# Consolidating the semaphore protocol of the fp32-split GNN kernel: one store semaphore for both layers with a starting credit, and fewer cross-engine waits around `res`, `xt`, `acc` and `ps_epi`

A Trainium2 kernel in raw Bass, reviewed for correctness before it was run.

## The reference

~~~python
import numpy as np
import jax
import jax.numpy as jnp
def _softmax(x, axis=-1):
    return jax.nn.softmax(x, axis=axis)
def _gelu(x):
    return jax.nn.gelu(x, approximate=True)
def _silu(x):
    return jax.nn.silu(x)
def _sigmoid(x):
    return jax.nn.sigmoid(x)
def _layernorm(x, axis=-1, eps=1e-05):
    m = jnp.mean(x, axis=axis, keepdims=True)
    v = jnp.var(x, axis=axis, keepdims=True)
    return (x - m) / jnp.sqrt(v + eps)
def _scatter_add(tgt, idx, src, axis=0):
    return tgt.at[idx].add(src)
def _segment_sum(src, seg, n):
    return jax.ops.segment_sum(src, seg, n)
kernel_name = 'mk_adj_resnorm_d2_adj_r2_35a902'
def setup_inputs(seed: int=0):
    np.random.seed(seed)
    _w = jnp.asarray
    def _rec_inputs():
        import jax
        import jax.numpy as jnp
        _gk = jax.random.key(seed)
        x = 7.22e-05 + 1 * jax.random.normal(jax.random.fold_in(_gk, 1), (4096, 256), jnp.float32)
        _w = (1.0 + jnp.arange(4096, dtype=jnp.float32)) ** (-0.5)
        _w = _w / _w.mean()
        _pij = jnp.clip(0.00390625 * _w[:, None] * _w[None, :], 0.0, 1.0)
        _a = jax.random.uniform(jax.random.fold_in(_gk, 2), (4096, 4096)) < _pij
        _a = jnp.logical_or(_a, jnp.eye(4096, dtype=bool))
        _af = _a.astype(jnp.float32)
        _af = _af * jax.random.uniform(jax.random.fold_in(_gk, 3), (4096, 4096), jnp.float32, 0.05, 1)
        adj = _af
        return (x, adj)
    x, adj = _rec_inputs()
    def _L0_gnn_setup():
        import jax, jax.numpy as jnp
        import numpy as np
        N = 8192
        F_IN = 256
        F_OUT = 256
        key = jax.random.key(seed)
        k = jax.random.split(key, 6)
        h = jax.random.normal(k[0], (N, F_IN), dtype=jnp.float32)
        adj = jax.random.uniform(k[1], (N, N), dtype=jnp.float32)
        W_neigh = jax.random.normal(k[2], (F_OUT, F_IN), dtype=jnp.float32) * (1.0 / np.sqrt(F_IN))
        b_neigh = jax.random.normal(k[3], (F_OUT,), dtype=jnp.float32) * 0.01
        W_self = jax.random.normal(k[4], (F_OUT, F_IN), dtype=jnp.float32) * (1.0 / np.sqrt(F_IN))
        b_self = jax.random.normal(k[5], (F_OUT,), dtype=jnp.float32) * 0.01
        return {'h': h, 'adj': adj, 'W_neigh': W_neigh, 'b_neigh': b_neigh, 'W_self': W_self, 'b_self': b_self}
    _L0_gnn_all = _L0_gnn_setup()
    _L0_gnn_in = {k: v for k, v in _L0_gnn_all.items() if k in ('W_neigh', 'b_neigh', 'W_self', 'b_self')}
    del _L0_gnn_all
    def _L1_gnn_setup():
        import jax, jax.numpy as jnp
        import numpy as np
        N = 4096
        DIN = 256
        DOUT = 256
        key = jax.random.key(seed)
        k1, k2, k3 = jax.random.split(key, 3)
        x = jax.random.normal(k1, (N, DIN), dtype=jnp.float32)
        adj = jax.random.uniform(k2, (N, N), dtype=jnp.float32)
        W = jax.random.normal(k3, (DIN, DOUT), dtype=jnp.float32) * (1.0 / np.sqrt(DIN))
        b = jnp.zeros((DOUT,), dtype=jnp.float32)
        return {'x': x, 'adj': adj, 'W': W, 'b': b}
    _L1_gnn_all = _L1_gnn_setup()
    _L1_gnn_in = {k: v for k, v in _L1_gnn_all.items() if k in ('W', 'b')}
    del _L1_gnn_all
    return {'x': x, 'adj': adj, 'L0_gnn_W_neigh': _L0_gnn_in['W_neigh'], 'L0_gnn_b_neigh': _L0_gnn_in['b_neigh'], 'L0_gnn_W_self': _L0_gnn_in['W_self'], 'L0_gnn_b_self': _L0_gnn_in['b_self'], 'L1_gnn_W': _L1_gnn_in['W'], 'L1_gnn_b': _L1_gnn_in['b']}
def reference(x, adj, L0_gnn_W_neigh, L0_gnn_b_neigh, L0_gnn_W_self, L0_gnn_b_self, L1_gnn_W, L1_gnn_b):
    import jax
    import jax.numpy as jnp
    def _L0_gnn_ref(h, adj, W_neigh, b_neigh, W_self, b_self):
        import jax, jax.numpy as jnp
        import numpy as np
        N = 8192
        F_IN = 256
        F_OUT = 256
        deg = jnp.sum(adj, axis=1, keepdims=True) + 1e-05
        adj_norm = adj / deg
        h_neigh = adj_norm @ h
        out = h_neigh @ W_neigh.T + b_neigh + h @ W_self.T + b_self
        return jax.nn.relu(out)
    def _L1_gnn_ref(x, adj, W, b):
        import jax, jax.numpy as jnp
        import numpy as np
        N = 4096
        DIN = 256
        DOUT = 256
        rowsum = adj.sum(axis=1)
        d_inv_sqrt = jnp.where(rowsum > 0, rowsum ** (-0.5), 0.0)
        normalized_adj = d_inv_sqrt[:, None] * adj * d_inv_sqrt[None, :]
        support = normalized_adj @ x
        out = support @ W + b
        return jax.nn.relu(out)
    x = _layernorm(x + _L0_gnn_ref(x, adj, L0_gnn_W_neigh, L0_gnn_b_neigh, L0_gnn_W_self, L0_gnn_b_self), axis=-1)
    x = _layernorm(x + _L1_gnn_ref(x, adj, L1_gnn_W, L1_gnn_b), axis=-1)
    return x
_drawn_inputs = setup_inputs
def setup_inputs(seed=0):
    import zlib
    import numpy as np
    out = dict(_drawn_inputs(seed))
    spreads = {'L1_gnn_b': (0.0, 0.1)}
    factors = {'L0_gnn_b_neigh': 8.0, 'L0_gnn_b_self': 8.0}
    for name, (base, spread) in spreads.items():
        noise = np.random.default_rng([zlib.crc32(name.encode()), seed]).standard_normal(out[name].shape)
        drawn = base * np.exp(spread * noise) if base else spread * noise
        out[name] = jnp.asarray(drawn.astype(out[name].dtype))
    for name, factor in factors.items():
        out[name] = (out[name] * factor).astype(out[name].dtype)
    return out
~~~

## The kernel before

This version passed the check below.

~~~python
import numpy as np
import concourse.bass as bass
from concourse import mybir
from contextlib import ExitStack
N = 4096
F = 256
P = 128
FH = F // P
JT = N // P
IB = 512
NB = N // IB
TB = IB // P
UJ = 2
NU = JT // UJ
UW = UJ * IB
RING = 4
XC = 4
NXC = JT // XC
ZOWN = JT - TB
EPS_DEG = 1e-5
EPS_NORM = 1e-5
TINY = 1e-35
def build(nc, x_nat, xt_in, adj_in, wn_in, bn_in, ws_in, bs_in, w1_in, b1_in, out):
    f32 = mybir.dt.float32
    f32r = mybir.dt.float32r
    ALU = mybir.AluOpType
    ACT = mybir.ActivationFunctionType
    ctx = ExitStack()
    with ctx:
        def sb(name, shape, dt=f32):
            return ctx.enter_context(nc.sbuf_tensor(name, shape, dt))
        def sem(name):
            return ctx.enter_context(nc.semaphore(name))
        x1_dram = nc.dram_tensor("x1_scratch", [NB, TB, P, F], f32, kind="Internal").ap()
        xs = sb("xs", [P, JT, 2, F], f32r)
        zs = sb("zs", [P, ZOWN, 2, F], f32r)
        raw = sb("raw", [P, RING, UW])
        hi = sb("hi", [P, RING, UW], f32r)
        lo = sb("lo", [P, RING, UW], f32r)
        acc = sb("acc", [P, 2, UW])
        st_hi = sb("st_hi", [P, FH, IB], f32r)
        st_lo = sb("st_lo", [P, FH, IB], f32r)
        xt = sb("xt_sb", [P, FH, IB])
        wn = sb("wn_sb", [P, 2, FH, F], f32r)
        ws = sb("ws_sb", [P, FH, F])
        w1_hi, w1_lo = xs[:, TB], xs[:, TB + 1]
        res = sb("res", [P, TB, F])
        tt = sb("tt", [P, TB, F])
        bias0 = sb("bias0", [P, F])
        bias1 = sb("bias1", [P, F])
        bias_s = sb("bias_s", [P, F])
        ones = sb("ones", [P, 1])
        root_in = sb("root_in", [P, 2 * TB])
        root = sb("root", [P, 2 * TB])
        inv_root = sb("inv_root", [P, 2 * TB])
        newton = sb("newton", [P, 2 * TB])
        rs = root_in[:, TB:2 * TB]
        rstd = inv_root[:, 0:TB]
        pos = sb("pos", [P, TB])
        rdeg = sb("rdeg", [P, TB])
        d_all = sb("d_all", [P, JT])
        d_cur = sb("d_cur", [P, TB])
        stats = sb("stats", [P, TB, 6])
        mv = sb("mv", [P, TB, 2])
        nmr = sb("nmr", [P, TB])
        ps_main = [ctx.enter_context(nc.psum_tensor(f"ps_main{i}", [P, FH, IB], f32)) for i in range(2)]
        ps_epi = ctx.enter_context(nc.psum_tensor("ps_epi", [P, TB, 2 * F], f32))
        raw_full = [sem(f"raw_full{s}") for s in range(RING)]
        x_full = [sem(f"x_full{s}") for s in range(2)]
        wn_full, w1_full, ws_full, bias_full = sem("wn_full"), sem("w1_full"), sem("ws_full"), sem("bias_full")
        xt_full, res_full = sem("xt_full"), sem("res_full")
        x1_stored, out_stored = sem("x1_stored"), sem("out_stored")
        ones_set = sem("ones_set")
        xh_ready, xl_ready = sem("xh_ready"), sem("xl_ready")
        wh_ready, wl_ready = sem("wh_ready"), sem("wl_ready")
        h_ready, l_ready, acc_done = sem("h_ready"), sem("l_ready"), sem("acc_done")
        unit_done = sem("unit_done")
        sth_ready, stl_ready = sem("sth_ready"), sem("stl_ready")
        rs_summed, rs_copied = sem("rs_summed"), sem("rs_copied")
        self_done, tile_done, tile_read = sem("self_done"), sem("tile_done"), sem("tile_read")
        res_used = sem("res_used")
        root_ready, root_taken = sem("root_ready"), sem("root_taken")
        norm_ready = sem("norm_ready")
        d_ready = sem("d_ready")
        x1_ready, zh_ready, z_ready = sem("x1_ready"), sem("zh_ready"), sem("z_ready")
        dve_chain = sem("dve_chain")
        block = ctx.enter_context(nc.Block())
        def slot(u):
            return u % RING
        def is_last(e):
            return isinstance(e, int) and e == NB - 1
        def z_tile(t, e):
            if is_last(e):
                return xs[:, t:t + 1]
            return zs[:, bass.ds(e * TB + t, 1)]
        def moving_weight(layer, part, k):
            if layer == 0:
                return wn[:, part, k, :]
            return (w1_lo if part else w1_hi)[:, k, :]
        def stationary(layer, part, jt, f):
            if layer == 0:
                return xs[:, jt, part, f * P:(f + 1) * P]
            src = zs[:, jt] if jt < ZOWN else xs[:, jt - ZOWN]
            return src[:, part, f * P:(f + 1) * P]
        def layers(eng, one_block, last_epilogue):
            for layer in range(2):
                one_block(layer, 0, 0, None if layer == 0 else (0, NB - 1))
                with eng.Fori(1, NB - 1, 2) as b:
                    one_block(layer, b, 1, (layer, b - 1))
                    one_block(layer, b + 1, 0, (layer, b))
                one_block(layer, NB - 1, 1, (layer, NB - 2))
            last_epilogue((1, NB - 1))
        @block.sync
        def _(sp):
            def load_x(c):
                if c >= 2:
                    sp.wait_ge(xl_ready, c - 1)
                dst = (res, tt)[c % 2]
                sp.dma_start(dst[:, :, :], x_nat[c]).then_inc(x_full[c % 2], 16)
            def one_block(layer, b, parity, epi):
                g0 = b * NU + layer * NB * NU
                for u in range(NU):
                    if not (epi is None and u < RING):
                        sp.wait_ge(l_ready, g0 + (u - RING + 1))
                        if layer == 0:
                            sp.wait_ge(acc_done, g0 + (u - RING + 1))
                        elif epi[0] == 0 and u == 0:
                            sp.wait_ge(acc_done, NB * NU)
                    sp.dma_start(raw[:, slot(u), :], adj_in[b, u]).then_inc(raw_full[slot(u)], 16)
                    if epi is None:
                        if u % 2 == 0:
                            load_x(u // 2)
                        if u == 3:
                            sp.dma_start(xt[:, :, 0:F], wn_in).then_inc(wn_full, 16)
                            sp.dma_start(ws[:, :, :], ws_in).then_inc(ws_full, 16)
                            for dst, src in ((bias0, bn_in), (bias_s, bs_in), (bias1, b1_in)):
                                sp.dma_start(dst[:, :], src.rearrange("(a n) -> a n", a=1).to_broadcast([P, F]))\
                                  .then_inc(bias_full, 16)
                    elif u == 2:
                        load_epilogue(*epi)
                    elif u == 9 and epi[0] == 0 and is_last(epi[1]):
                        sp.wait_ge(self_done, NB)
                        sp.dma_start(xt[:, :, 0:F], w1_in).then_inc(w1_full, 16)
            def load_epilogue(layer, e):
                if layer == 0:
                    sp.wait_ge(wl_ready, 1)
                    sp.wait_ge(self_done, e)
                    sp.dma_start(xt[:, :, :], xt_in[e]).then_inc(xt_full, 16)
                    sp.wait_ge(xl_ready, NXC)
                if layer == 1:
                    sp.wait_ge(x1_stored, NB * 16)
                sp.wait_ge(res_used, e + layer * NB)
                rows = x_nat[e] if layer == 0 else x1_dram[e].rearrange("t p f -> p t f")
                sp.dma_start(res[:, :, :], rows).then_inc(res_full, 16)
            def last_epilogue(epi):
                load_epilogue(*epi)
                sp.wait_ge(out_stored, NB * 16)
            layers(sp, one_block, last_epilogue)
        @block.gpsimd
        def _(pool):
            pool.memset(ones[:, :], 1.0).then_inc(ones_set, 1)
        @block.scalar
        def _(act):
            def epilogue(layer, e, v):
                n = e + layer * NB
                if v == 3:
                    act.wait_ge(unit_done, (n + 1) * NU)
                    ps = ps_main[parity_of[0]]
                    act.activation(st_hi[:, :, :], ps[:, :, :], ACT.Copy).then_inc(sth_ready, 1)
                if v == 10:
                    act.wait_ge(root_ready, n + 1)
                    m = 2 * TB if layer == 0 else TB
                    act.activation(root[:, 0:m], root_in[:, 0:m], ACT.Sqrt).then_inc(root_taken, 1)
                if v == 12:
                    act.wait_ge(norm_ready, n + 1)
                    for t in range(TB):
                        act.activation(tt[:, t, :], tt[:, t, :], ACT.Identity, bias=nmr[:, t:t + 1],
                                       scale=rstd[:, t:t + 1]).then_inc(x1_ready, 1)
                    act.wait_ge(x1_ready, (n + 1) * TB)
                    if layer == 0:
                        for t in range(TB):
                            act.activation(z_tile(t, e)[:, 0, 0, :], tt[:, t, :], ACT.Copy,
                                           scale=d_cur[:, t:t + 1]).then_inc(zh_ready, 1)
                        act.dma_start(x1_dram[e].rearrange("t p f -> p t f"), tt[:, :, :]).then_inc(x1_stored, 16)
                    else:
                        act.dma_start(out[e].rearrange("t p f -> p t f"), tt[:, :, :]).then_inc(out_stored, 16)
            parity_of = [0]
            def one_block(layer, b, parity, epi):
                parity_of[0] = 1 - parity
                g0 = b * NU + layer * NB * NU
                k0 = b * (NU // RING) + layer * NB * (NU // RING)
                for u in range(NU):
                    if epi is None:
                        if u % 2 == 0:
                            c = u // 2
                            act.wait_ge(x_full[c % 2], 16 * (c // 2 + 1))
                            act.activation(xs[:, c * XC:(c + 1) * XC, 0, :], (res, tt)[c % 2][:, :, :],
                                           ACT.Copy).then_inc(xh_ready, 1)
                        if u == 5:
                            act.wait_ge(wn_full, 16)
                            act.activation(wn[:, 0], xt[:, :, 0:F], ACT.Copy).then_inc(wh_ready, 1)
                    else:
                        epilogue(*epi, u)
                        if epi[0] == 0 and is_last(epi[1]) and u == 11:
                            act.wait_ge(w1_full, 16)
                            act.activation(w1_hi, xt[:, :, 0:F], ACT.Copy).then_inc(wh_ready, 1)
                    act.wait_ge(raw_full[slot(u)], (k0 + (u // RING + 1)) * 16)
                    if not (epi is None and u < RING):
                        act.wait_ge(unit_done, g0 + (u - RING + 1))
                    act.activation(hi[:, slot(u), :], raw[:, slot(u), :], ACT.Copy).then_inc(h_ready, 1)
            def last_epilogue(epi):
                parity_of[0] = 1
                for v in range(NU):
                    epilogue(*epi, v)
            layers(act, one_block, last_epilogue)
        LINKS = (3 + 3 * TB - 1 + 5, 1 + 2 * TB - 1 + 5)
        @block.vector
        def _(dve):
            parity_of = [0]
            links = [0, 0]
            def link(ins):
                links[0] += 1
                ins.then_inc(dve_chain, 1)
                dve.wait_ge(dve_chain, links[1] + links[0])
            def epilogue(layer, e, v):
                n = e + layer * NB
                if v == 0:
                    links[0] = 0
                links[1] = e * LINKS[layer] + (NB * LINKS[0] if layer else 0)
                if v == 3:
                    dve.wait_ge(sth_ready, n + 1)
                    ps = ps_main[parity_of[0]]
                    dve.tensor_tensor(st_lo[:, :, :], ps[:, :, :], st_hi[:, :, :].bitcast(f32),
                                      ALU.subtract).then_inc(stl_ready, 1)
                if v == 4 and layer == 0:
                    dve.wait_ge(rs_summed, e + 1)
                    link(dve.tensor_copy(rs, ps_epi[:, TB - 1, 0:TB]))
                    link(dve.tensor_scalar(rdeg[:, :], rs, EPS_DEG, None, ALU.add))
                    link(dve.reciprocal(rdeg[:, :], rdeg[:, :]))
                    dve.tensor_scalar(pos[:, :], rs, 0.0, None, ALU.is_gt).then_inc(rs_copied, 1)
                    dve.tensor_scalar(rs, rs, TINY, None, ALU.max)
                if v == 4 and layer == 1:
                    link(dve.tensor_copy(d_cur[:, :], d_all[:, bass.ds(e * TB, TB)]))
                if 5 <= v < 5 + TB:
                    t = v - 5
                    dve.wait_ge(tile_done, n * TB + (t + 1))
                    if t == 0:
                        dve.wait_ge(x1_stored, NB * 16 if layer else e * 16)
                        if layer == 1:
                            dve.wait_ge(out_stored, e * 16)
                    row, prod = tt[:, t, :], ps_epi[:, t]
                    if layer == 0:
                        link(dve.scalar_tensor_tensor(out=row, in0=prod[:, 0:F], scalar=rdeg[:, t:t + 1],
                                                      in1=bias0[:, :], op0=ALU.mult, op1=ALU.add))
                        dve.tensor_tensor(row, prod[:, F:2 * F], row, ALU.add).then_inc(tile_read, 1)
                        dve.wait_ge(tile_read, n * TB + (t + 1))
                    else:
                        dve.scalar_tensor_tensor(out=row, in0=prod[:, 0:F], scalar=d_cur[:, t:t + 1],
                                                 in1=bias1[:, :], op0=ALU.mult, op1=ALU.add)\
                           .then_inc(tile_read, 1)
                        dve.wait_ge(tile_read, n * TB + (t + 1))
                    if t == 0:
                        dve.wait_ge(res_full, (n + 1) * 16)
                    ins = dve.scalar_tensor_tensor(out=row, in0=row, scalar=0.0, in1=res[:, t, :],
                                                   op0=ALU.max, op1=ALU.add)
                    if t == TB - 1:
                        ins.then_inc(res_used, 1)
                        dve.wait_ge(res_used, n + 1)
                    else:
                        link(ins)
                    link(dve.bn_stats(stats[:, t, :], row))
                if v == 9:
                    for t in range(TB):
                        last = dve.bn_aggr(mv[:, t, :], stats[:, t, :])
                    link(last)
                    dve.tensor_scalar(root_in[:, 0:TB], mv[:, :, 1], EPS_NORM, None, ALU.add)\
                       .then_inc(root_ready, 1)
                if v == 10:
                    m = 2 * TB if layer == 0 else TB
                    dve.wait_ge(root_taken, n + 1)
                    r, q, a = inv_root[:, 0:m], newton[:, 0:m], root_in[:, 0:m]
                    link(dve.reciprocal(r, root[:, 0:m]))
                    link(dve.scalar_tensor_tensor(out=q, in0=a, scalar=-0.5, in1=r, op0=ALU.mult, op1=ALU.mult))
                    link(dve.tensor_tensor(q, q, r, ALU.mult))
                    link(dve.scalar_tensor_tensor(out=r, in0=q, scalar=1.5, in1=r, op0=ALU.add, op1=ALU.mult))
                    if layer == 0:
                        r_sum = inv_root[:, TB:2 * TB]
                        dve.tensor_tensor(d_cur[:, :], r_sum, pos[:, :], ALU.mult).then_inc(d_ready, 1)
                        dve.tensor_tensor(d_all[:, bass.ds(e * TB, TB)], r_sum, pos[:, :], ALU.mult)
                    dve.scalar_tensor_tensor(out=nmr[:, :], in0=mv[:, :, 0], scalar=-1.0, in1=rstd,
                                             op0=ALU.mult, op1=ALU.mult).then_inc(norm_ready, 1)
                if v == 13 and layer == 0:
                    for t in range(TB):
                        dve.wait_ge(zh_ready, n * TB + (t + 1))
                        z = z_tile(t, e)
                        dve.scalar_tensor_tensor(out=z[:, 0, 1, :], in0=tt[:, t, :], scalar=d_cur[:, t:t + 1],
                                                 in1=z[:, 0, 0, :].bitcast(f32), op0=ALU.mult,
                                                 op1=ALU.subtract).then_inc(z_ready, 1)
            def one_block(layer, b, parity, epi):
                parity_of[0] = 1 - parity
                g0 = b * NU + layer * NB * NU
                for u in range(NU):
                    if epi is None:
                        if u % 2 == 0:
                            c = u // 2
                            dve.wait_ge(xh_ready, c + 1)
                            at = slice(c * XC, (c + 1) * XC)
                            dve.tensor_tensor(xs[:, at, 1, :], (res, tt)[c % 2][:, :, :],
                                              xs[:, at, 0, :].bitcast(f32), ALU.subtract).then_inc(xl_ready, 1)
                        if u == 5:
                            dve.wait_ge(wh_ready, 1)
                            dve.tensor_tensor(wn[:, 1], xt[:, :, 0:F], wn[:, 0].bitcast(f32),
                                              ALU.subtract).then_inc(wl_ready, 1)
                        if u == 7:
                            dve.wait_ge(bias_full, 48)
                            dve.tensor_tensor(bias0[:, :], bias0[:, :], bias_s[:, :], ALU.add)
                    else:
                        epilogue(*epi, u)
                        if epi[0] == 0 and is_last(epi[1]) and u == 11:
                            dve.wait_ge(wh_ready, 2)
                            dve.tensor_tensor(w1_lo, xt[:, :, 0:F], w1_hi.bitcast(f32),
                                              ALU.subtract).then_inc(wl_ready, 1)
                    dve.wait_ge(h_ready, g0 + (u + 1))
                    dve.tensor_tensor(lo[:, slot(u), :], raw[:, slot(u), :], hi[:, slot(u), :].bitcast(f32),
                                      ALU.subtract).then_inc(l_ready, 1)
                    if layer == 0:
                        a = acc[:, parity, :]
                        if u == 0:
                            if epi is not None:
                                dve.wait_ge(rs_summed, b - 1)
                            dve.tensor_copy(a, raw[:, slot(u), :]).then_inc(acc_done, 1)
                        else:
                            dve.wait_ge(acc_done, g0 + u)
                            dve.tensor_tensor(a, a, raw[:, slot(u), :], ALU.add).then_inc(acc_done, 1)
            def last_epilogue(epi):
                parity_of[0] = 1
                for v in range(NU):
                    epilogue(*epi, v)
            layers(dve, one_block, last_epilogue)
        @block.tensor
        def _(pe):
            def epilogue(layer, e, u):
                n = e + layer * NB
                par = parity_of[0]
                if u == 0 and layer == 0:
                    pe.wait_ge(acc_done, (e + 1) * NU)
                    pe.wait_ge(ones_set, 1)
                    pe.wait_ge(tile_read, e * TB)
                    for t in range(TB):
                        for q in range(UJ):
                            at = q * IB + t * P
                            last = pe.matmul(ps_epi[:, TB - 1, t:t + 1], acc[:, par, at:at + P], ones[:, :],
                                             start=(q == 0), stop=(q == UJ - 1))
                    last.then_inc(rs_summed, 1)
                if 1 <= u < 1 + TB:
                    t = u - 1
                    if t == 0:
                        pe.wait_ge(stl_ready, n + 1)
                        if layer == 1:
                            pe.wait_ge(wl_ready, 2)
                            pe.wait_ge(tile_read, n * TB)
                        else:
                            pe.wait_ge(wl_ready, 1)
                            pe.wait_ge(ws_full, 16)
                            pe.wait_ge(xt_full, (e + 1) * 16)
                    if t == TB - 1 and layer == 0:
                        pe.wait_ge(rs_copied, e + 1)
                    rows = slice(t * P, (t + 1) * P)
                    if layer == 0:
                        for k in range(FH):
                            last = pe.matmul(ps_epi[:, t, F:2 * F], xt[:, k, rows], ws[:, k, :],
                                             start=(k == 0), stop=(k == FH - 1))
                        if t == TB - 1:
                            last.then_inc(self_done, 1)
                    passes = [(st_hi, 0), (st_hi, 1), (st_lo, 0)]
                    for k in range(FH):
                        for q, (st, part) in enumerate(passes):
                            last = pe.matmul(ps_epi[:, t, 0:F], st[:, k, rows], moving_weight(layer, part, k),
                                             start=(k == 0 and q == 0), stop=(k == FH - 1 and q == 2))
                    last.then_inc(tile_done, 1)
            parity_of = [0]
            def one_block(layer, b, parity, epi):
                parity_of[0] = 1 - parity
                g0 = b * NU + layer * NB * NU
                ps = ps_main[parity]
                for u in range(NU):
                    if epi is None and u % 2 == 0:
                        pe.wait_ge(xl_ready, u // 2 + 1)
                    if layer == 1 and epi[0] == 0:
                        pe.wait_ge(z_ready, UJ * (u + 1))
                    pe.wait_ge(l_ready, g0 + (u + 1))
                    for q in range(UJ):
                        jt = u * UJ + q
                        cols = slice(q * IB, (q + 1) * IB)
                        for f in range(FH):
                            for i, (part, mov) in enumerate(((0, hi), (0, lo), (1, hi))):
                                last = pe.matmul(ps[:, f, :], stationary(layer, part, jt, f), mov[:, slot(u), cols],
                                                 start=(jt == 0 and i == 0), stop=(jt == JT - 1 and i == 2))
                    last.then_inc(unit_done, 1)
                    if epi is not None:
                        epilogue(*epi, u)
            def last_epilogue(epi):
                parity_of[0] = 1
                for u in range(NU):
                    epilogue(*epi, u)
            layers(pe, one_block, last_epilogue)
def kernel(x, adj, L0_gnn_W_neigh, L0_gnn_b_neigh, L0_gnn_W_self, L0_gnn_b_self, L1_gnn_W, L1_gnn_b):
    import concourse.bacc as bacc
    from concourse.bass_utils import run_bass_kernel_spmd
    as_np = np.asarray
    x, adj = as_np(x), as_np(adj)
    def contraction_rows(w):
        return np.ascontiguousarray(w.reshape(FH, P, F).transpose(1, 0, 2))
    arrays = {
        "x_nat": np.ascontiguousarray(x.reshape(NB, TB, P, F).transpose(0, 2, 1, 3)),
        "xt": np.ascontiguousarray(x.T.reshape(FH, P, NB, IB).transpose(2, 1, 0, 3)),
        "adj_t": np.ascontiguousarray(adj.T.reshape(NU, UJ, P, NB, IB).transpose(3, 0, 2, 1, 4))
                   .reshape(NB, NU, P, UW),
        "wn": contraction_rows(as_np(L0_gnn_W_neigh).T),
        "bn": as_np(L0_gnn_b_neigh),
        "ws": contraction_rows(as_np(L0_gnn_W_self).T),
        "bs": as_np(L0_gnn_b_self),
        "w1": contraction_rows(as_np(L1_gnn_W)),
        "b1": as_np(L1_gnn_b),
    }
    nc = bacc.Bacc("TRN2", target_bir_lowering=False, num_devices=1)
    args = [nc.dram_tensor(name, a.shape, mybir.dt.from_np(a.dtype), kind="ExternalInput").ap()
            for name, a in arrays.items()]
    out = nc.dram_tensor("out", (NB, TB, P, F), mybir.dt.float32, kind="ExternalOutput").ap()
    build(nc, *args, out)
    r = run_bass_kernel_spmd(nc, [arrays], core_ids=[0])
    return r.results[0]["out"].reshape(N, F)
~~~

## The change

The change thins out the kernel's hand-written synchronisation. The two store semaphores become one, `tt_stored`, which GpSimd opens with a credit of 16 so that epilogue `n` always waits for `(n + 1) * 16`. Waits on `res_used`, `self_done`, `rs_summed` and `tile_read` are dropped where another wait on the same path already gives the order. The last residual add joins the `dve_chain` links, and `LINKS` is recounted to match.

~~~diff
--- before.py
+++ after.py
@@ -49,8 +49,9 @@
         bias0 = sb("bias0", [P, F])
         bias1 = sb("bias1", [P, F])
         bias_s = sb("bias_s", [P, F])
         ones = sb("ones", [P, 1])
+        free_mark = sb("free_mark", [P, 1])
         root_in = sb("root_in", [P, 2 * TB])
         root = sb("root", [P, 2 * TB])
         inv_root = sb("inv_root", [P, 2 * TB])
         newton = sb("newton", [P, 2 * TB])
@@ -68,18 +69,17 @@
         raw_full = [sem(f"raw_full{s}") for s in range(RING)]
         x_full = [sem(f"x_full{s}") for s in range(2)]
         wn_full, w1_full, ws_full, bias_full = sem("wn_full"), sem("w1_full"), sem("ws_full"), sem("bias_full")
         xt_full, res_full = sem("xt_full"), sem("res_full")
-        x1_stored, out_stored = sem("x1_stored"), sem("out_stored")
+        tt_stored = sem("tt_stored")
         ones_set = sem("ones_set")
         xh_ready, xl_ready = sem("xh_ready"), sem("xl_ready")
         wh_ready, wl_ready = sem("wh_ready"), sem("wl_ready")
         h_ready, l_ready, acc_done = sem("h_ready"), sem("l_ready"), sem("acc_done")
         unit_done = sem("unit_done")
         sth_ready, stl_ready = sem("sth_ready"), sem("stl_ready")
         rs_summed, rs_copied = sem("rs_summed"), sem("rs_copied")
         self_done, tile_done, tile_read = sem("self_done"), sem("tile_done"), sem("tile_read")
-        res_used = sem("res_used")
         root_ready, root_taken = sem("root_ready"), sem("root_taken")
         norm_ready = sem("norm_ready")
         d_ready = sem("d_ready")
         x1_ready, zh_ready, z_ready = sem("x1_ready"), sem("zh_ready"), sem("z_ready")
@@ -143,23 +143,22 @@
                         sp.dma_start(xt[:, :, 0:F], w1_in).then_inc(w1_full, 16)
             def load_epilogue(layer, e):
                 if layer == 0:
                     sp.wait_ge(wl_ready, 1)
-                    sp.wait_ge(self_done, e)
                     sp.dma_start(xt[:, :, :], xt_in[e]).then_inc(xt_full, 16)
                     sp.wait_ge(xl_ready, NXC)
                 if layer == 1:
-                    sp.wait_ge(x1_stored, NB * 16)
-                sp.wait_ge(res_used, e + layer * NB)
+                    sp.wait_ge(tt_stored, (NB + 1) * 16)
                 rows = x_nat[e] if layer == 0 else x1_dram[e].rearrange("t p f -> p t f")
                 sp.dma_start(res[:, :, :], rows).then_inc(res_full, 16)
             def last_epilogue(epi):
                 load_epilogue(*epi)
-                sp.wait_ge(out_stored, NB * 16)
+                sp.wait_ge(tt_stored, (2 * NB + 1) * 16)
             layers(sp, one_block, last_epilogue)
         @block.gpsimd
         def _(pool):
             pool.memset(ones[:, :], 1.0).then_inc(ones_set, 1)
+            pool.memset(free_mark[:, :], 0.0).then_inc(tt_stored, 16)
         @block.scalar
         def _(act):
             def epilogue(layer, e, v):
                 n = e + layer * NB
@@ -180,11 +179,11 @@
                     if layer == 0:
                         for t in range(TB):
                             act.activation(z_tile(t, e)[:, 0, 0, :], tt[:, t, :], ACT.Copy,
                                            scale=d_cur[:, t:t + 1]).then_inc(zh_ready, 1)
-                        act.dma_start(x1_dram[e].rearrange("t p f -> p t f"), tt[:, :, :]).then_inc(x1_stored, 16)
+                        act.dma_start(x1_dram[e].rearrange("t p f -> p t f"), tt[:, :, :]).then_inc(tt_stored, 16)
                     else:
-                        act.dma_start(out[e].rearrange("t p f -> p t f"), tt[:, :, :]).then_inc(out_stored, 16)
+                        act.dma_start(out[e].rearrange("t p f -> p t f"), tt[:, :, :]).then_inc(tt_stored, 16)
             parity_of = [0]
             def one_block(layer, b, parity, epi):
                 parity_of[0] = 1 - parity
                 g0 = b * NU + layer * NB * NU
@@ -212,9 +211,9 @@
                 parity_of[0] = 1
                 for v in range(NU):
                     epilogue(*epi, v)
             layers(act, one_block, last_epilogue)
-        LINKS = (3 + 3 * TB - 1 + 5, 1 + 2 * TB - 1 + 5)
+        LINKS = (3 + 3 * TB + 5, 1 + 2 * TB + 5)
         @block.vector
         def _(dve):
             parity_of = [0]
             links = [0, 0]
@@ -244,11 +243,9 @@
                 if 5 <= v < 5 + TB:
                     t = v - 5
                     dve.wait_ge(tile_done, n * TB + (t + 1))
                     if t == 0:
-                        dve.wait_ge(x1_stored, NB * 16 if layer else e * 16)
-                        if layer == 1:
-                            dve.wait_ge(out_stored, e * 16)
+                        dve.wait_ge(tt_stored, (n + 1) * 16)
                     row, prod = tt[:, t, :], ps_epi[:, t]
                     if layer == 0:
                         link(dve.scalar_tensor_tensor(out=row, in0=prod[:, 0:F], scalar=rdeg[:, t:t + 1],
                                                       in1=bias0[:, :], op0=ALU.mult, op1=ALU.add))
@@ -260,15 +257,10 @@
                            .then_inc(tile_read, 1)
                         dve.wait_ge(tile_read, n * TB + (t + 1))
                     if t == 0:
                         dve.wait_ge(res_full, (n + 1) * 16)
-                    ins = dve.scalar_tensor_tensor(out=row, in0=row, scalar=0.0, in1=res[:, t, :],
-                                                   op0=ALU.max, op1=ALU.add)
-                    if t == TB - 1:
-                        ins.then_inc(res_used, 1)
-                        dve.wait_ge(res_used, n + 1)
-                    else:
-                        link(ins)
+                    link(dve.scalar_tensor_tensor(out=row, in0=row, scalar=0.0, in1=res[:, t, :],
+                                                  op0=ALU.max, op1=ALU.add))
                     link(dve.bn_stats(stats[:, t, :], row))
                 if v == 9:
                     for t in range(TB):
                         last = dve.bn_aggr(mv[:, t, :], stats[:, t, :])
@@ -325,10 +317,8 @@
                                       ALU.subtract).then_inc(l_ready, 1)
                     if layer == 0:
                         a = acc[:, parity, :]
                         if u == 0:
-                            if epi is not None:
-                                dve.wait_ge(rs_summed, b - 1)
                             dve.tensor_copy(a, raw[:, slot(u), :]).then_inc(acc_done, 1)
                         else:
                             dve.wait_ge(acc_done, g0 + u)
                             dve.tensor_tensor(a, a, raw[:, slot(u), :], ALU.add).then_inc(acc_done, 1)
@@ -344,9 +334,8 @@
                 par = parity_of[0]
                 if u == 0 and layer == 0:
                     pe.wait_ge(acc_done, (e + 1) * NU)
                     pe.wait_ge(ones_set, 1)
-                    pe.wait_ge(tile_read, e * TB)
                     for t in range(TB):
                         for q in range(UJ):
                             at = q * IB + t * P
                             last = pe.matmul(ps_epi[:, TB - 1, t:t + 1], acc[:, par, at:at + P], ones[:, :],
@@ -357,9 +346,8 @@
                     if t == 0:
                         pe.wait_ge(stl_ready, n + 1)
                         if layer == 1:
                             pe.wait_ge(wl_ready, 2)
-                            pe.wait_ge(tile_read, n * TB)
                         else:
                             pe.wait_ge(wl_ready, 1)
                             pe.wait_ge(ws_full, 16)
                             pe.wait_ge(xt_full, (e + 1) * 16)
~~~

## The check

The check is the build for the chip, then a run in the instruction-level simulator with its race detector on. The run must end, and the outputs must be finite and agree with the reference within bounds. The ways it can end:

A. it passes
B. a data race: two accesses to the same memory (SBUF, PSUM or DRAM) that nothing orders, a PSUM bank conflict among them
C. a semaphore race: a wait that different increments can meet, or an increment or clear that is not ordered with a wait and can change what the wait sees
D. deadlock or hang: instructions wait on each other for ever, whether the build finds the cycle, the simulator stops, or the run times out
E. NaN or inf turns up in an output or on the way
F. wrong values: finite, but they differ from the reference by more than the check allows
G. a read of memory that was never written or still holds another tile's data, or an access out of bounds
H. the build refuses the kernel: no space, an operand or instruction that the hardware rules do not allow, or a check of the builder such as low-precision accumulation
I. the chip stops the program with an error

## The review, before the run

The arithmetic and layouts do not change, so the review covers each removed wait and the merged semaphore. NU is 16, RING 4, TB 4 and NB 8.

**`res` reload without `res_used`.** SP loads `res` at `u == 2` of block b. By then it has waited `l_ready >= g0 - 1`, so DVE has finished unit 14 of block b-1.
- DVE reads `res` at v = 5..8 of that block. Each read is now a `link(...)`, whose wait DVE passes before any later `lo` write.
- The chain is therefore read, `dve_chain` wait, `lo`, `l_ready`, SP.
- For `last_epilogue`, SP's last ring wait is `g0 + 12`, which is unit 11 of block 7 and also lies after v = 8.
- The first load, over x staging, keeps `xl_ready, NXC`.

**`xt` reload without `self_done, e`.** PE reads `xt` for epilogue e-1 during block e, u = 1..4.
- At v = 8 of block e, DVE waits for the fourth `tile_done`. A later matmul than the last self matmul carries that increment, and PE completes matmuls in order.
- The `l_ready` wait at block e+1, u = 2 covers unit 14, so the reload is ordered.
- The w1 load still waits `self_done, NB`.

**`acc` reuse without `rs_summed, b - 1`.** `acc[:, parity]` at block b was last read by PE for e = b-2, during block b-1. DVE already waits `rs_summed, e + 1` = b-1 at v = 4 of block b-1, earlier in its own stream.

**`ps_epi` without the two `tile_read` waits.**
- Each t is exactly one 2 KiB bank. The row-sum matmuls write bank 3.
- In layer 0, PE waits `acc_done, (e + 1) * NU`. DVE posts that at unit 15 of block e, after its `tile_read` wait at v = 8 of the same block.
- In layer 1, `stl_ready, n + 1` comes from DVE v = 3 of the current epilogue, after every read of the previous one. This holds for `last_epilogue` too.
- `rs_copied` still guards bank 3 between the row-sum copy and tile 3.

**`tt_stored` counts.**
- There is one credit of 16 plus 16 stores of 16, for a final 17 * 16 = 272. SP waits `(2 * NB + 1) * 16` = 272.
- The x1 reload waits `(NB + 1) * 16` = 144, the credit plus all eight layer-0 stores.
- DVE waits `(n + 1) * 16` before overwriting `tt`, the credit plus stores 0..n-1.
- Store n is issued only after DVE passed that wait and `norm_ready` and `x1_ready` followed. Stores never overlap, so no partial count from a later DMA can fill an earlier wait.
- At n = 0 only the memset can supply the 16. It is therefore ordered before store 0, and each threshold has one possible set of increments.

**`LINKS`.**
- Layer 0 has 3 at v = 4, 3 per tile, 1 at v = 9 and 4 at v = 10, which is 3 + 12 + 5 = 20.
- Layer 1 has 1 + 8 + 5 = 14.
- Both match the new tuple, so the base `e * LINKS[layer]` holds across the `Fori` trips.

**Hang.** The only new dependency is DVE on an unconditional GpSimd memset that waits for nothing. No reference to `x1_stored`, `out_stored` or `res_used` remains.

**Space and uninitialised reads.** Large tensors take 209,920 bytes per partition and small ones well under 1 KiB, against about 212,992 usable. `free_mark` is written and never read.

**Numerics.** The operations and operands are the same. The final residual add differs only in the semaphore it signals.

**Least trusted place.** This is `pool.memset(free_mark[:, :], 0.0).then_inc(tt_stored, 16)`. A compute instruction adds 16 to a semaphore that DMAs also raise. The Trainium skill's overview describes compute increments as 1, and its DMA page (DMA: Bandwidth & Descriptors) advises a dedicated semaphore that is 0 at first DMA use. A builder or detector that enforced this would object. The order itself is sound: memset, DVE wait, `norm_ready`, ACT, first store.

Chances: A 76, B 6, C 6, D 3, E 1, F 1, G 1, H 5, I 1.

Forecast: A

## The result

The version passed the check.

## Why

The change removes waits and merges two semaphores without changing any operand. It holds because every removed order is still implied by a wait that remains. None of the slips described below was run.

**`tt` and `tt_stored`.** GpSimd's `pool.memset(free_mark[:, :], 0.0).then_inc(tt_stored, 16)` supplies the first 16. DVE then waits `dve.wait_ge(tt_stored, (n + 1) * 16)`, which is the credit plus stores 0 to n-1.
- Store n is issued only after DVE has passed that wait, through `norm_ready` and `x1_ready`. Two stores are therefore never in flight together, and no partial count can fill an earlier threshold.
- The sixteen stores and the credit make 272, which is what SP's last wait asks for.
- With `n * 16`, DVE could overwrite `tt` while store n-1 was still reading it. Without the credit, the first epilogue would wait for a store that depends on that same epilogue.

**`LINKS`.** The residual add now always calls `link`, so a layer-0 epilogue makes 3 + 12 + 5 = 20 links and a layer-1 epilogue makes 1 + 8 + 5 = 14. The new tuple gives both numbers. With the old 19, the first link of epilogue 1 would wait for 20, a value epilogue 0 had already reached. The following DVE instruction would then read its predecessor's result unordered.

**`res` and `xt`.** SP reloads both at `u == 2`, after `l_ready >= g0 - 1`, so unit 14 of the previous block has finished.
- DVE's last `res` read is at v = 8 of that block. Its `dve_chain` wait is passed before the `lo` write of unit 8.
- At the same v, DVE waits for the fourth `tile_done`, which follows PE's last read of `xt`. This step relies on matmuls completing in program order, as the Trainium skill states in "TensorE: Matmul & The Clock Gate".
- In `last_epilogue`, SP's latest ring wait is `g0 + 12`, which covers unit 11. This is where the margin is smallest. With RING = 8, for which SBUF has no room here, the same wait would cover only unit 7, and the final `res` load would no longer be ordered after the read at v = 8.

**`acc`.** The removed wait in block b asked for `rs_summed` at b-1. DVE had already waited for `e + 1` = b-1 at v = 4 of block b-1, so for b >= 2 the removed line was an exact repeat; at b = 1 it asked for 0.

**`ps_epi`.** Each t occupies one bank.
- For the row sums, `pe.wait_ge(acc_done, (e + 1) * NU)` needs DVE's unit 15 of block e. That comes after its `tile_read` wait at v = 8.
- In layer 1, `pe.wait_ge(stl_ready, n + 1)` needs DVE's v = 3, which comes after every read of the previous epilogue.
- Inside one epilogue, `rs_copied` still keeps tile 3 from overwriting the row sums before they are copied. PE's `l_ready` wait at u = 4 gives this order too, because DVE passes the copy's `dve_chain` wait at v = 4 before it writes `lo` of unit 4.

The pass covers the whole edit at once. No run with a single wait left out is shown, so which of the remaining waits are strictly necessary is an argument from the code. The pass does show that the builder and the race detector accepted an increment of 16 on a compute instruction here.

## On a chip

No chip run is shown. The credit departs from both rules the review cites, a compute increment of 1 and a semaphore that is 0 at first DMA use, so how a chip handles `tt_stored` is left open by the simulator pass.

## The review in hindsight

The forecast was right. The deciding step was replacing each removed wait with a named path rather than trusting that it was redundant. For `res` the review wrote "read, `dve_chain` wait, `lo`, `l_ready`, SP" and put unit numbers on it. It then checked `last_epilogue` separately, where SP's final ring wait reaches only unit 11.

The counting of `tt_stored` and `LINKS` closed the other two risks, including the point that stores never overlap and so cannot lend partial counts to one another.

Its least trusted place, the compute increment of 16 on a semaphore that DMAs also raise, was a reasonable doubt that the build and the race detector settled for the check, though not for a chip. The review separated the builder's possible objection from the ordering, which it found sound. It did not say that the `res` and `xt` orders depend on the size of RING, but with RING = 4 this does not affect the result.

## What to carry to other kernels

When a wait is removed as redundant, write out the remaining chain from the last access to the reuse with unit numbers, and repeat it for the final trip, where the ring waits stop early. When an instruction joins or leaves a counted semaphore chain, recount the increments of each trip and check the base used by the second trip. When a wait asks for the count of only some of the DMAs that share one semaphore, show that each later DMA is issued only after that count was awaited; the Trainium skill's "DMA: Bandwidth & Descriptors" warns that overlapping DMAs can fill each other's thresholds.
